# A change to a kernel

A Trainium2 kernel in raw Bass. Each change is traced through the code before it is run; then its result is given, and at the end why.

## The inputs

From the reference program:

~~~python
kernel_name = 'mk_vit_tower_d1_tok_img512_r4_a40001'
~~~

The reference program's inputs, by name, type and shape:

~~~text
x: float32 [16, 96, 96, 3]
L0_tok_conv_w: float32 [16, 16, 15, 128]
L0_tok_conv_b: float32 [128]
L0_tok_gamma: float32 [128]
L0_tok_beta: float32 [128]
L0_tok_dense_w: float32 [128, 128]
L0_tok_dense_b: float32 [128]
L0_attn_Wq: float32 [4, 128, 128]
L0_attn_Wk: float32 [4, 128, 128]
L0_attn_Wv: float32 [4, 128, 128]
L0_attn_rms_w: float32 [4, 8, 16]
L0_attn_Wo: float32 [4, 128, 128]
L0_attn_bo: float32 [4, 128]
L0_attn_diffw: float32 [4]
L0_attn_g_ffn: float32 [4, 128]
L0_attn_b_ffn: float32 [4, 128]
L0_attn_W1: float32 [4, 512, 128]
L0_attn_b1: float32 [4, 512]
L0_attn_W2: float32 [4, 128, 512]
L0_attn_b2: float32 [4, 128]
L0_attn_g_f: float32 [128]
L0_attn_b_f: float32 [128]
L0_ffn_switch_w: float32 [16, 128]
L0_ffn_switch_b: float32 [16]
L0_ffn_expert_w: float32 [16, 128, 128]
L0_ffn_expert_b: float32 [16, 128]
~~~

## The kernel

This version passes the check below. Parts that the changes do not touch are left out, as marked.

~~~python
from contextlib import ExitStack
import numpy as np
import concourse.bass as bass
from concourse import mybir
F32 = mybir.dt.float32
BF16 = mybir.dt.bfloat16
ALU = mybir.AluOpType
ACT = mybir.ActivationFunctionType
AX_X = mybir.AxisListType.X
IMGS, SIDE, CH, PATCH = 16, 96, 3, 16
GRID = SIDE // PATCH
SEQ = GRID * GRID
TOK = IMGS * SEQ
D = 128
LAYERS, HEADS, MLP, EXPERTS = 4, 8, 512, 16
EDIM = D // HEADS
FDIM = EDIM // 2
CAPACITY = int(1.2 * TOK / EXPERTS)
EPS_TOK, EPS_LN, EPS_RMS = 1e-3, 1e-5, 1.1920929e-07
PAIRS = IMGS // 2
HALF = TOK // 2
HPAIR = PAIRS // 2
CHUNK = 96
HCH = HALF // CHUNK
RCH = 2 * SEQ
HSUB = HEADS * 2 // 2
MC = MLP // D
WIN = PATCH + 2
RHO = 6
ROWG = WIN // RHO
KWIN = RHO * WIN
ROWPITCH = SIDE * CH + 48
TOKROWS = IMGS * GRID
C_IDENT, C_MEAN, C_SAMEIMG, C_SUMIMG = 0, 128, 256, 384
C_RMS, C_SUB, C_SELQ, C_CUM, C_ONE = 416, 418, 426, 462, 558
C_RANK, C_TOP, C_BOT, C_POW, C_END = 654, 670, 671, 672, 676
V_BO, V_G, V_B, V_B2, V_B1, V_RMS = 0, 4, 8, 12, 16, 32
V_CONVB, V_GAMMA, V_BETA, V_DENSEB, V_GF, V_BF, V_END = 40, 41, 42, 43, 44, 45, 46
L_BO, L_G, L_B, L_B2, L_B1, L_RMS, L_NDW, L_OMD, L_END = 0, 1, 2, 3, 4, 8, 12, 13, 14
# ... lines 40 to 59 left out
    def __init__(self, eng, sem):
        self.eng, self.sem, self.base, self.n = eng, sem, 0, 0
    def step(self, ins):
        self.n += 1
        ins.then_inc(self.sem, 1)
        self.eng.wait_ge(self.sem, self.base + self.n)
    def rebase(self, base):
        self.base, self.n = base, 0
DVE_BEFORE, DVE_LAYER = 6, 19
def vit_tower(nc, x, conv_w, conv_b, gamma, beta, dense_w, dense_b, Wq, Wk, Wv, rms_w, Wo, bo, diffw,
              g_ffn, b_ffn, W1, b1, W2, b2, g_f, b_f, switch_w, switch_b, expert_w, expert_b, consts, out):
    ctx = ExitStack()
    with ctx:
        def sb(name, shape, dt=F32):
            return ctx.enter_context(nc.sbuf_tensor(name, shape, dt))
        def sem(name):
            return ctx.enter_context(nc.semaphore(name))
        ps = ctx.enter_context(nc.psum_tensor("ps", [128, 8, 512], F32))
        cst = sb("cst", [128, C_END])
        ident = cst[:, C_IDENT:C_IDENT + 128]
        meanw = cst[:, C_MEAN:C_MEAN + 128]
# ... lines 81 to 88 left out
        lp = sb("lp", [128, L_END])
# ... lines 90 to 97 left out
        X = sb("X", [128, TOK])
        X1 = sb("X1", [128, TOK])
        H0 = sb("H0", [128, TOK])
        xc = sb("xc", [128, TOK])
        sq = sb("sq", [128, TOK])
        hn = sb("hn", [128, TOK])
        ms = sb("ms", [CHUNK, 2, 4])
        rs = sb("rs", [CHUNK, 2, 4])
        rmsb = sb("rmsb", [128, 2, HALF])
# ... lines 107 to 111 left out
        tWo = sb("tWo", [128, 2, 2, 128])
        tW1 = sb("tW1", [128, MC, 128])
        tW2 = sb("tW2", [128, MC, 128])
        b1e = sb("b1e", [128, MC])
# ... lines 116 to 128 left out
        osq = sb("osq", [128, 2, PAIRS, SEQ])
        xa = hn[:, :].rearrange("p (t n) -> p t n", t=2)
        gact = sb("gact", [128, 2, MC, HALF])
# ... lines 132 to 137 left out
        NCH = TOK // CHUNK
# ... lines 139 to 149 left out
        names = """in_x in_top in_bot in_w in_w4 in_c in_vec in_dense in_sw in_layer in_exp out_done
            halo_zero w_zero att_zero ximg_ok win_done xT_tr xT_cp_a xT_cp_v weff_done conv_done dense_done
            cstb_done vec_tr vcol_done params_done lp_done dvc
            ln_src ln_mean ln_cent ln_sq ln_stat ln_var ln_rs ln_rb h_done x_ready
            tr_qkv tr_wo tr_w1 tr_w2 wo_dup w_qkv w_o w_1 w_2 b1_ps b1_done
            qk_proj v_proj qk_ev v_ev q_sb k_sb qx_done kx_done sc_max sc_read nmax_done dmax_done scores_done exp_done pv_done
            o_done osq_done wo_ps rms_ps rms_ms rms_r rms_rb rms_sb ffn1 gelu_done ffn2
            sw_tr swT_done exp_tr exp_cp_a exp_cp_v lg_ps lg_done eg_done oh_done cum_ps route_done route_tr routeT_done
            mask_ps xm_done exp_ps rp_ps rp_sb y_done y_tr fin_a fin_v acopy""".split()
        S = {n: sem(n) for n in names}
        def half(t):
            return slice(HALF * t, HALF * t + HALF)
        def of_image(tokens, j):
            return tokens.rearrange("p (a j q) -> p a j q", j=2, q=SEQ)[:, :, j, :]
        def cols(bank, n, rows=slice(0, 128), at=0):
            return ps[rows, bank, at:at + n]
        SHIFTS = [(1, 1), (1, 0), (1, 2), (0, 1), (2, 1)]
        BANK_QKV = [(0, 1, 6), (4, 5, 7)]
        BANK_UP = [2, 3, 4, 5, 0, 1, 2, 3]
        NTR = ROWG * CH * 2
        def load_shifted(eng, g, landed):
            du, dv = SHIFTS[g]
            for r in range(RHO):
                a0 = 1 if r < du else 0
                i0 = RHO * a0 + r - du
                n = (PATCH - 1 - i0) // RHO + 1
                dst = wshift[WIN * r + dv:WIN * r + dv + PATCH, g, a0:a0 + n, :]
                src = conv_w[i0::RHO, :, CH * g:CH * g + CH, :].rearrange("i j c d -> j i (c d)")
                eng.dma_start(dst, src).then_inc(landed, 16)
        block = ctx.enter_context(nc.Block())
        @block.sync
# ... lines 181 to 193 left out
            def load_layer(l):
                for n, w in enumerate((Wq, Wk, Wv, Wo)):
                    sp.dma_start(nqkvo[:, n, :], w[bass.ds(l, 1), :, :].rearrange("l a b -> (l a) b")).then_inc(S["in_layer"], 16)
                sp.dma_start(nW1[:, :, :], W1[bass.ds(l, 1), :, :].rearrange("l (m p) d -> p (l m) d", p=128)).then_inc(S["in_layer"], 16)
                sp.dma_start(nW2[:, :, :], W2[bass.ds(l, 1), :, :].rearrange("l p (m k) -> p (l m) k", m=MC)).then_inc(S["in_layer"], 16)
# ... lines 199 to 208 left out
        def _(pool):
# ... lines 210 to 232 left out
            def power(n, t):
                pool.wait_ge(S["ln_var"], 2 * n + t + 1)
                nc.gpsimd.tensor_tensor(rs[:, t, 0:HCH], ms[:, t, 0:HCH], cst[0:CHUNK, C_POW:C_POW + HCH],
                                        ALU.pow).then_inc(S["ln_rs"], 1)
# ... lines 237 to 240 left out
            with pool.Fori(0, LAYERS) as l:
                pool.wait_ge(S["in_layer"], 96 * l + 96)
                ones_of_heads = cst[:, C_ONE:C_ONE + EDIM].rearrange("p (h e) -> p h e", h=1).broadcast_to([128, HEADS, EDIM])
                for j in range(2):
                    cols_of_heads = nqkvo[:, 3, :].rearrange("p (h e) -> p h e", e=EDIM)
                    nc.gpsimd.tensor_tensor(nWo2[:, :, :, j, :].rearrange("p s c e -> p (s c) e"),
                                            cols_of_heads, ones_of_heads, ALU.mult).then_inc(S["wo_dup"], 1)
                for p in range(PAIRS):
                    pool.wait_ge(S["nmax_done"], PAIRS * l + p + 1)
                    if p >= 2:
                        pool.wait_ge(S["scores_done"], PAIRS * l + p - 1)
                    nc.gpsimd.tensor_tensor(dmax[:, p % 2, :, :], selq_b.rearrange("p (a q) -> p a q", a=1).broadcast_to([128, 2 * HSUB, SEQ]),
                                            nmax[:, p % 2, :].rearrange("p (a q) -> p a q", q=1).broadcast_to([128, 2 * HSUB, SEQ]),
                                            ALU.mult).then_inc(S["dmax_done"], 1)
                for t in range(2):
                    pool.wait_ge(S["rms_ms"], 2 * l + t + 1)
                    nc.gpsimd.tensor_tensor(rs[0:RCH, t, 0:4], ms[0:RCH, t, 0:4], cst[0:RCH, C_POW:C_POW + 4],
                                            ALU.pow).then_inc(S["rms_r"], 1)
                for t in range(2):
                    power(l + 2, t)
            for n in (LAYERS + 2, LAYERS + 3):
                for t in range(2):
                    power(n, t)
        @block.scalar
        def _(act):
            act.wait_ge(S["in_c"], 16)
            act.wait_ge(S["in_top"], 16)
            act.wait_ge(S["in_bot"], 16)
            nc.scalar.activation(ximg[:, 0, :], ximg[:, 0, :], ACT.Copy, scale=cst[0:TOKROWS, C_TOP:C_TOP + 1]).then_inc(S["ximg_ok"], 1)
            nc.scalar.activation(ximg[:, WIN - 1, :], ximg[:, WIN - 1, :], ACT.Copy, scale=cst[0:TOKROWS, C_BOT:C_BOT + 1]).then_inc(S["ximg_ok"], 1)
            for g in range(0, NTR, 2):
                act.wait_ge(S["xT_tr"], g + 1)
                nc.scalar.copy(xT[:, g // 2, 0:3, :], cols(g % 6, 3 * TOKROWS, slice(0, KWIN)).rearrange("p (w n) -> p w n", w=3)).then_inc(S["xT_cp_a"], 1)
            act.wait_ge(S["vec_tr"], 1)
            nc.scalar.copy(vcol[:, :], cols(6, V_END, at=400)).then_inc(S["vcol_done"], 1)
            def square(n, t):
                act.wait_ge(S["ln_cent"], 2 * n + t + 1)
                nc.scalar.activation(sq[:, half(t)], xc[:, half(t)], ACT.Square).then_inc(S["ln_sq"], 1)
# ... lines 279 to 282 left out
            with act.Fori(0, LAYERS) as l:
# ... lines 284 to 289 left out
                for t in range(2):
# ... lines 291 to 296 left out
                    for j in range(2):
                        r = slice(64 * j, 64 * j + 64)
                        nc.scalar.copy(qdb[r, pr, :, j, 0:SEQ].rearrange("p a u q -> p u a q"), q_v[r])
                    act.wait_ge(S["k_sb"], 2 * l + t + 1)
                    for j in range(2):
                        r = slice(64 * j, 64 * j + 64)
                        last = nc.scalar.copy(kd[r, pr, :, j, 0:SEQ].rearrange("p a u q -> p u a q"), k_v[r])
                    last.then_inc(S["qk_ev"], 1)
                    act.wait_ge(S["v_proj"], 2 * l + t + 1)
                    for j in range(2):
                        r = slice(64 * j, 64 * j + SEQ)
                        last = nc.scalar.copy(vd[r, pr, :, j, :], cols(bv, 512, r).rearrange("p (a h e) -> p a h e", a=HPAIR, h=HEADS))
                    last.then_inc(S["v_ev"], 1)
                for p in range(PAIRS):
                    b = 2 + 2 * (p % 2)
                    act.wait_ge(S["scores_done"], PAIRS * l + p + 1)
                    if p >= 2:
                        act.wait_ge(S["pv_done"], PAIRS * l + p - 1)
                    nc.scalar.activation(pT[:, p % 2, :, :], ps[:, b:b + 2, 0:HALF], ACT.Exp,
                                         scale=float(FDIM) ** -0.5).then_inc(S["exp_done"], 1)
                    if p >= 2:
                        act.wait_ge(S["o_done"], PAIRS * l + p - 1)
                        nc.scalar.activation(osq[:, :, p - 2, :], o[:, :, p - 2, :], ACT.Square).then_inc(S["osq_done"], 1)
                for p in (PAIRS - 2, PAIRS - 1):
                    act.wait_ge(S["o_done"], PAIRS * l + p + 1)
                    nc.scalar.activation(osq[:, :, p, :], o[:, :, p, :], ACT.Square).then_inc(S["osq_done"], 1)
                for t in range(2):
                    act.wait_ge(S["rms_rb"], 2 * l + t + 1)
                    nc.scalar.copy(rmsb[:, t, :], cols(2 + t, HALF)).then_inc(S["rms_sb"], 1)
                for t in range(2):
                    square(l + 2, t)
                act.wait_ge(S["b1_done"], l + 1)
                for t in range(2):
                    for m in range(MC):
                        act.wait_ge(S["ffn1"], 2 * MC * l + MC * t + m + 1)
                        nc.scalar.activation(gact[:, t, m, :], cols(BANK_UP[MC * t + m], HALF), ACT.Gelu,
                                             bias=b1e[:, m:m + 1]).then_inc(S["gelu_done"], 1)
            for t in range(2):
                square(LAYERS + 2, t)
            act.wait_ge(S["sw_tr"], 1)
            nc.scalar.copy(swT[:, :], cols(0, EXPERTS)).then_inc(S["swT_done"], 1)
            for g in range(0, 4, 2):
                act.wait_ge(S["exp_tr"], g + 1)
                nc.scalar.copy(texp[:, 4 * g:4 * g + 4, :], cols(2 + g, 512)).then_inc(S["exp_cp_a"], 1)
            for t in range(2):
                square(LAYERS + 3, t)
            act.wait_ge(S["lg_done"], 1)
            nc.scalar.activation(eg[:, :, :], lg[:, :, :], ACT.Exp).then_inc(S["eg_done"], 1)
            act.wait_ge(S["rp_ps"], 1)
            nc.scalar.copy(rpb[:, :].rearrange("p (t n) -> p t n", t=2), ps[:, 0:2, 0:HALF]).then_inc(S["rp_sb"], 1)
            act.wait_ge(S["y_tr"], 1)
            nc.scalar.copy(fin[:, 0:HCH, :], cols(2, HCH * 128, slice(0, CHUNK))).then_inc(S["fin_a"], 1)
        @block.vector
        def _(dve):
# ... lines 351 to 368 left out
            for g in range(1, NTR, 2):
                dve.wait_ge(S["xT_tr"], g + 1)
                nc.vector.tensor_copy(xT[:, g // 2, 3:6, :], cols(g % 6, 3 * TOKROWS, slice(0, KWIN)).rearrange("p (w n) -> p w n", w=3)).then_inc(S["xT_cp_v"], 1)
            dve.wait_ge(S["in_w"], 16 * 4 * RHO)
            dve.wait_ge(S["in_w4"], 16 * RHO)
# ... lines 374 to 379 left out
            for t in range(2):
                dve.wait_ge(S["conv_done"], t + 1)
                nc.vector.tensor_scalar(X1[:, half(t)], cols(6 + t, HALF), vcol[:, V_CONVB:V_CONVB + 1], None, ALU.add).then_inc(S["ln_src"], 1)
            def center(n, t, src):
                dve.wait_ge(S["ln_mean"], 2 * n + t + 1)
                nc.vector.tensor_tensor(xc[:, half(t)], src[:, half(t)], cols(6 + t, HALF), ALU.subtract).then_inc(S["ln_cent"], 1)
            def variance(n, t, eps):
                dve.wait_ge(S["ln_stat"], 2 * n + t + 1)
                nc.vector.tensor_scalar(ms[:, t, 0:HCH], cols(6 + t, HCH, slice(0, CHUNK), 300), eps, None, ALU.add).then_inc(S["ln_var"], 1)
            for t in range(2):
                center(0, t, X1)
            for t in range(2):
                variance(0, t, EPS_TOK)
            for t in range(2):
                dve.wait_ge(S["ln_rb"], t + 1)
                chain.step(nc.vector.scalar_tensor_tensor(hn[:, half(t)], xc[:, half(t)], vcol[:, V_GAMMA:V_GAMMA + 1],
                                                          cols(6 + t, HALF), ALU.mult, ALU.mult))
                nc.vector.tensor_scalar(hn[:, half(t)], hn[:, half(t)], vcol[:, V_BETA:V_BETA + 1], None, ALU.add).then_inc(S["h_done"], 1)
            for t in range(2):
                dve.wait_ge(S["dense_done"], t + 1)
                nc.vector.tensor_scalar(H0[:, half(t)], cols(t, HALF), vcol[:, V_DENSEB:V_DENSEB + 1], None, ALU.add).then_inc(S["ln_src"], 1)
            nc.vector.tensor_copy(params[:, :, 0:4].rearrange("p l k -> p k l"), vcol[:, 0:16].rearrange("p (k l) -> p k l", k=4))
            nc.vector.tensor_copy(params[:, :, L_B1:L_B1 + MC], vcol[:, V_B1:V_B1 + 16].rearrange("p (l m) -> p l m", l=LAYERS))
# ... lines 403 to 416 left out
                nc.vector.tensor_tensor(X[:, half(t)], xc[:, half(t)], cols(6 + t, HALF), ALU.mult).then_inc(S["x_ready"], 1)
            assert chain.n == DVE_BEFORE, chain.n
            dve.wait_ge(S["params_done"], 1)
            with dve.Fori(0, LAYERS) as l:
# ... lines 421 to 429 left out
                def spread(t, queries, keys):
                    pr = slice(HPAIR * t, HPAIR * t + HPAIR)
                    for buf, src, done in ((qx, qS, queries), (kxb, kSb, keys)):
                        for a in done:
                            last = nc.vector.tensor_scalar(buf[:, pr, :, a, :].rearrange("p a u q -> p u a q"), src[:, t, :, :, :],
                                                           cst[:, C_SUB + a:C_SUB + a + 1], None, ALU.mult)
                            if a == HSUB - 1:
                                last.then_inc(S["qx_done" if buf is qx else "kx_done"], 1)
                def keys_bf16(t):
                    dve.wait_ge(S["qk_proj"], 2 * l + t + 1)
                    nc.vector.tensor_copy(kSb[:, t, :, :, :], cols(BANK_QKV[t][1], HALF).rearrange("p (u a q) -> p u a q", u=2, q=SEQ)).then_inc(S["k_sb"], 1)
                    dve.wait_ge(S["k_sb"], 2 * l + t + 1)
                def maxima(p):
                    dve.wait_ge(S["sc_max"], PAIRS * l + p + 1)
                    if p >= 2:
                        dve.wait_ge(S["dmax_done"], PAIRS * l + p - 1)
                    nc.vector.tensor_reduce(nmax[:, p % 2, :], ps[:, 0:2, 0:HALF].rearrange("p u (a k) -> p u a k", k=SEQ),
                                            AX_X, ALU.max, negate=True).then_inc(S["nmax_done"], 1)
                def normalize(p):
                    b = 6 + p % 2
                    dve.wait_ge(S["pv_done"], PAIRS * l + p + 1)
                    sums = cols(b, 144, at=144).rearrange("p (s i q) -> p s i q", s=2, i=2)
                    vals = cols(b, 144).rearrange("p (s i q) -> p s i q", s=2, i=2)
                    r, w = rden[:, p % 2], on[:, p % 2]
                    chain.step(nc.vector.reciprocal(r, sums))
                    chain.step(nc.vector.tensor_tensor(w, vals, r, ALU.mult))
                    nc.vector.scalar_tensor_tensor(o[:, :, p, :], w[:, :, 1, :], lp[:, L_NDW:L_NDW + 1], w[:, :, 0, :],
                                                   ALU.mult, ALU.add).then_inc(S["o_done"], 1)
                every = range(HSUB)
                keys_bf16(0)
                spread(0, (), every)
                dve.wait_ge(S["q_sb"], 2 * l + 1)
                spread(0, every, ())
                maxima(0)
                keys_bf16(1)
                dve.wait_ge(S["q_sb"], 2 * l + 2)
                maxima(1)
                spread(1, (), every)
# ... lines 468 to 473 left out
                maxima(4)
                spread(1, range(6, 8), ())
                normalize(2)
                for p in range(5, PAIRS):
                    maxima(p)
                    normalize(p - 2)
                normalize(PAIRS - 2)
                normalize(PAIRS - 1)
                for t in range(2):
                    dve.wait_ge(S["rms_ps"], 2 * l + t + 1)
                    nc.vector.tensor_scalar(ms[0:RCH, t, :], cols(t, 4, slice(0, RCH), 300), EPS_RMS, None, ALU.add).then_inc(S["rms_ms"], 1)
                dve.wait_ge(S["b1_ps"], l + 1)
                nc.vector.tensor_tensor(b1e[:, :], lp[:, L_B1:L_B1 + MC], cols(7, MC, at=400), ALU.add).then_inc(S["b1_done"], 1)
                for t in range(2):
                    dve.wait_ge(S["rms_sb"], 2 * l + t + 1)
                    dve.wait_ge(S["wo_ps"], 2 * l + t + 1)
                    chain.step(nc.vector.scalar_tensor_tensor(xa[:, t, :], rmsb[:, t, :], lp[:, L_OMD:L_OMD + 1], cols(t, HALF), ALU.mult, ALU.mult))
                    nc.vector.scalar_tensor_tensor(X1[:, half(t)], xa[:, t, :], lp[:, L_BO:L_BO + 1], X[:, half(t)],
                                                   ALU.add, ALU.add).then_inc(S["ln_src"], 1)
                for t in range(2):
                    center(l + 2, t, X1)
                for t in range(2):
                    variance(l + 2, t, EPS_LN)
                for t in range(2):
                    dve.wait_ge(S["ln_rb"], 2 * l + 4 + t + 1)
                    nc.vector.scalar_tensor_tensor(hn[:, half(t)], xc[:, half(t)], lp[:, L_G:L_G + 1], cols(6 + t, HALF),
                                                   ALU.mult, ALU.mult).then_inc(S["h_done"], 1)
                for t in range(2):
                    dve.wait_ge(S["ffn2"], 2 * l + t + 1)
                    ins = nc.vector.scalar_tensor_tensor(X[:, half(t)], cols(6 + t, HALF), lp[:, L_B2:L_B2 + 1], X1[:, half(t)],
                                                         ALU.add, ALU.add)
                    ins.then_inc(S["x_ready"], 1)
                assert chain.n == DVE_LAYER, chain.n
            chain.rebase(DVE_LAYER * LAYERS + DVE_BEFORE)
            n = LAYERS + 2
# ... lines 509 to 512 left out
            for t in range(2):
                dve.wait_ge(S["ln_rb"], 2 * n + t + 1)
                chain.step(nc.vector.scalar_tensor_tensor(hn[:, half(t)], xc[:, half(t)], vcol[:, V_GF:V_GF + 1], cols(6 + t, HALF),
                                                          ALU.mult, ALU.mult))
# ... lines 517 to 528 left out
                nc.vector.tensor_tensor(X[:, half(t)], xc[:, half(t)], cols(6 + t, HALF), ALU.mult).then_inc(S["x_ready"], 1)
            dve.wait_ge(S["lg_ps"], 1)
            dve.wait_ge(S["in_sw"], 48)
            def over(v):
                return v.rearrange("p (c e) -> p c e", e=1).broadcast_to([CHUNK, NCH, EXPERTS])
# ... lines 534 to 574 left out
        def _(pe):
            mm = nc.tensor.matmul
            def turn(dst, src, k):
                return nc.tensor.transpose(dst, src, ident[0:k, 0:k])
# ... lines 579 to 594 left out
                    ins = mm(cols(6 + t, HALF), wshift[:, 0, k // CH, D * (k % CH):D * (k % CH) + D],
                             xT[:, k, :, 48 * t:48 * t + 48].rearrange("p w n -> p n w"), start=(k == 0), stop=(k == ROWG * CH - 1))
                ins.then_inc(S["conv_done"], 1)
            def mean(n, t, src, ready, value):
                pe.wait_ge(ready, value)
                mm(cols(6 + t, HALF), meanw, src[:, half(t)], start=True, stop=True).then_inc(S["ln_mean"], 1)
            def stat(n, t):
                pe.wait_ge(S["ln_sq"], 2 * n + t + 1)
                for c in range(HCH):
                    ins = mm(cols(6 + t, 1, slice(0, CHUNK), 300 + c), sq[:, HALF * t + CHUNK * c:HALF * t + CHUNK * c + CHUNK],
                             meanw[:, 0:1], start=True, stop=True)
                ins.then_inc(S["ln_stat"], 1)
            def bcast(n, t):
                pe.wait_ge(S["ln_rs"], 2 * n + t + 1)
                for c in range(HCH):
                    ins = mm(cols(6 + t, CHUNK, at=CHUNK * c), rs[:, t, c:c + 1].broadcast_to([CHUNK, 128]), ident[0:CHUNK, 0:CHUNK],
                             start=True, stop=True)
                ins.then_inc(S["ln_rb"], 1)
            def norm(n, src, ready, value):
                for t in range(2):
                    mean(n, t, src, ready, value + t)
                for t in range(2):
                    stat(n, t)
                for t in range(2):
                    bcast(n, t)
# ... lines 620 to 627 left out
            with pe.Fori(0, LAYERS) as l:
# ... lines 629 to 636 left out
                for m in range(MC):
                    ins = turn(cols(2, 128, at=128 * m), nW1[:, m, :], 128)
                ins.then_inc(S["tr_w1"], 1)
                for m in range(MC):
                    ins = turn(cols(3, 128, at=128 * m), nW2[:, m, :], 128)
                ins.then_inc(S["tr_w2"], 1)
                pe.wait_ge(S["w_qkv"], l + 1)
                for t in range(2):
                    bq, bk, bv = BANK_QKV[t]
                    pe.wait_ge(S["x_ready"], 2 * l + t + 1)
                    if t == 1:
                        pe.wait_ge(S["w_o"], l + 1)
                    for b, n in ((bq, 0), (bk, 1)):
                        for u in range(2):
                            for j in range(2):
                                ins = mm(cols(b, HALF // 2, slice(64 * j, 64 * j + 64), HALF // 2 * u), tqkv[:, n, 64 * u:64 * u + 64],
                                         of_image(X[:, half(t)], j), start=True, stop=True)
                    ins.then_inc(S["qk_proj"], 1)
                    for a in range(HPAIR):
                        for j in range(2):
                            at = HALF * t + 2 * SEQ * a + SEQ * j
                            ins = mm(cols(bv, 128, slice(64 * j, 64 * j + SEQ), 128 * a), X[:, at:at + SEQ], tqkv[:, 2, :], start=True, stop=True)
                    ins.then_inc(S["v_proj"], 1)
                def approx(p):
                    t = p // HPAIR
                    pe.wait_ge(S["qk_ev"], 2 * l + t + 1)
                    pe.wait_ge(S["kx_done"], 2 * l + t + 1)
                    if p >= 1:
                        pe.wait_ge(S["nmax_done"], PAIRS * l + p)
                    for u in range(2):
                        ins = mm(cols(u, HALF), qdb[:, p, u, :, :].rearrange("p j q -> p (j q)"), kxb[:, p, u, :, :], start=True, stop=True)
                    ins.then_inc(S["sc_max"], 1)
                def scores(p):
                    b = 2 + 2 * (p % 2)
                    pe.wait_ge(S["qx_done"], 2 * l + p // HPAIR + 1)
                    if p == 0:
                        pe.wait_ge(S["w_1"], l + 1)
                        pe.wait_ge(S["w_2"], l + 1)
                    if p == 1:
                        pe.wait_ge(S["qk_ev"], 2 * l + 2)
                    if p >= 2:
                        pe.wait_ge(S["exp_done"], PAIRS * l + p - 1)
                    for u in range(2):
                        mm(cols(b + u, HALF), kd[:, p, u, :, :].rearrange("p j q -> p (j q)"), qx[:, p, u, :, :], start=True, stop=False)
                def less_max(p):
                    b = 2 + 2 * (p % 2)
                    pe.wait_ge(S["dmax_done"], PAIRS * l + p + 1)
                    for u in range(2):
                        ins = mm(cols(b + u, HALF), sameimg_b, dmax[:, p % 2, HSUB * u:HSUB * u + HSUB, :], start=False, stop=True)
                    ins.then_inc(S["scores_done"], 1)
                def values(p):
                    b = 6 + p % 2
                    pe.wait_ge(S["exp_done"], PAIRS * l + p + 1)
                    if p < 2:
                        pe.wait_ge(S["v_ev"], 2 * l + 2)
                    if p >= 2:
                        pe.wait_ge(S["o_done"], PAIRS * l + p - 1)
                    for h in range(HEADS):
                        u, c = h // 4, h % 4
                        w = pT[:, p % 2, u, 2 * SEQ * c:2 * SEQ * c + 2 * SEQ]
                        r = slice(32 * c, 32 * c + 32)
                        mm(cols(b, 2 * SEQ, r, 2 * SEQ * u), vd[:, p, h, :, :].rearrange("p j e -> p (j e)"), w, start=True, stop=True)
                        ins = mm(cols(b, 2 * SEQ, r, 144 + 2 * SEQ * u), cst[:, C_SUMIMG:C_SUMIMG + 32], w, start=True, stop=True)
                    ins.then_inc(S["pv_done"], 1)
                approx(0)
                for p in range(PAIRS):
                    scores(p)
                    if p + 1 < PAIRS:
                        approx(p + 1)
                    if p >= 1:
                        values(p - 1)
                    less_max(p)
                values(PAIRS - 1)
                for t in range(2):
                    pe.wait_ge(S["o_done"], PAIRS * l + HPAIR * t + HPAIR)
                    if t == 0:
                        pe.wait_ge(S["w_o"], l + 1)
                    for j in range(2):
                        for s in range(2):
                            ins = mm(of_image(cols(t, HALF), j), tWo[:, s, j, :],
                                     o[:, s, HPAIR * t:HPAIR * t + HPAIR, :].rearrange("p a q -> p (a q)"), start=(s == 0), stop=(s == 1))
                    ins.then_inc(S["wo_ps"], 1)
                    pe.wait_ge(S["osq_done"], PAIRS * l + HPAIR * t + HPAIR)
                    for c in range(2):
                        for s in range(2):
                            a = HPAIR * t + 2 * c
                            ins = mm(cols(t, 2, slice(0, RCH), 300 + 2 * c), osq[:, s, a:a + 2, :].rearrange("p a q -> p (a q)"),
                                     cst[:, C_RMS:C_RMS + 2], start=(s == 0), stop=(s == 1))
                    ins.then_inc(S["rms_ps"], 1)
                for m in range(MC):
                    ins = mm(cols(7, 1, at=400 + m), tW1[:, m, :], lp[:, L_B:L_B + 1], start=True, stop=True)
                ins.then_inc(S["b1_ps"], 1)
                for t in range(2):
                    pe.wait_ge(S["rms_r"], 2 * l + t + 1)
                    for j in range(2):
                        for c in range(2):
                            ins = mm(of_image(cols(2 + t, HALF), j)[:, 2 * c:2 * c + 2, :], rs[0:RCH, t, 2 * c + j:2 * c + j + 1].broadcast_to([RCH, 128]),
                                     ident[0:RCH, 0:RCH], start=True, stop=True)
                    ins.then_inc(S["rms_rb"], 1)
                pe.wait_ge(S["b1_done"], l + 1)
                norm(l + 2, X1, S["ln_src"], 2 * l + 5)
                for t in range(2):
                    pe.wait_ge(S["h_done"], 2 * l + 2 + t + 1)
                    for m in range(MC):
                        if t == 1 and m >= 2:
                            pe.wait_ge(S["gelu_done"], 2 * MC * l + m - 1)
                        mm(cols(BANK_UP[MC * t + m], HALF), tW1[:, m, :], hn[:, half(t)], start=True, stop=True).then_inc(S["ffn1"], 1)
                for t in range(2):
                    for m in range(MC):
                        pe.wait_ge(S["gelu_done"], 2 * MC * l + MC * t + m + 1)
                        ins = mm(cols(6 + t, HALF), tW2[:, m, :], gact[:, t, m, :], start=(m == 0), stop=(m == MC - 1))
                    ins.then_inc(S["ffn2"], 1)
            pe.wait_ge(S["in_exp"], 16)
            pe.wait_ge(S["in_sw"], 48)
            n = LAYERS + 2
# ... lines 752 to 787 left out
            def mask(e):
                b = 2 + 2 * (e % 2)
                if e >= 2:
                    pe.wait_ge(S["xm_done"], e - 1)
                for t in range(2):
                    ins = mm(cols(b + t, HALF), identb[0:EXPERTS + 2, e:e + 1].broadcast_to([EXPERTS + 2, 128]), routeTb[:, half(t)],
                             start=True, stop=True)
                ins.then_inc(S["mask_ps"], 1)
# ... lines 796 to 817 left out
_ORDER = ['x', 'L0_tok_conv_w', 'L0_tok_conv_b', 'L0_tok_gamma', 'L0_tok_beta', 'L0_tok_dense_w', 'L0_tok_dense_b',
# ... lines 819 to 821 left out
def kernel(**inputs):
# ... lines 823 to 826 left out
    for name in _ORDER + ['consts']:
        a = constants() if name == 'consts' else np.ascontiguousarray(inputs[name])
        arrays[f"in_{name}_dram"] = a
        args.append(nc.dram_tensor(f"in_{name}_dram", a.shape, mybir.dt.from_np(a.dtype), kind="ExternalInput").ap())
    args.append(nc.dram_tensor("out_0_dram", (IMGS, SEQ, D), F32, kind="ExternalOutput").ap())
# ... lines 832 to 835 left out
~~~

## The check

Each version is built for the chip and then run in the instruction-level simulator with its race detector on. The run must end, and the outputs must be finite and agree with the reference within bounds. A version can fail by a data race, a semaphore race, a deadlock, NaN or inf, wrong values, a read of memory that it has not written, or a refusal by the build. The simulator fills memory that was never written with NaN and refuses most reads of bytes that still belong to an earlier tile.

## Change 1, to the kernel above

~~~diff
--- before.py
+++ after.py
@@ -165,7 +165,11 @@
             return ps[rows, bank, at:at + n]
         SHIFTS = [(1, 1), (1, 0), (1, 2), (0, 1), (2, 1)]
         BANK_QKV = [(0, 1, 6), (4, 5, 7)]
-        BANK_UP = [2, 3, 4, 5, 0, 1, 2, 3]
+        BANK_VALUE = [6, 7, 6, 7, 6, 6, 6, 6]
+        BANK_NORM = [6, 7]
+        BANK_POST = [7, 0]
+        BANK_WO = [7, 1]
+        BANK_UP = [2, 3, 4, 5, 1, 2, 3, 4]
         NTR = ROWG * CH * 2
         def load_shifted(eng, g, landed):
             du, dv = SHIFTS[g]
@@ -245,19 +249,24 @@
                     cols_of_heads = nqkvo[:, 3, :].rearrange("p (h e) -> p h e", e=EDIM)
                     nc.gpsimd.tensor_tensor(nWo2[:, :, :, j, :].rearrange("p s c e -> p (s c) e"),
                                             cols_of_heads, ones_of_heads, ALU.mult).then_inc(S["wo_dup"], 1)
-                for p in range(PAIRS):
+                def diagonal(p):
                     pool.wait_ge(S["nmax_done"], PAIRS * l + p + 1)
                     if p >= 2:
                         pool.wait_ge(S["scores_done"], PAIRS * l + p - 1)
                     nc.gpsimd.tensor_tensor(dmax[:, p % 2, :, :], selq_b.rearrange("p (a q) -> p a q", a=1).broadcast_to([128, 2 * HSUB, SEQ]),
                                             nmax[:, p % 2, :].rearrange("p (a q) -> p a q", q=1).broadcast_to([128, 2 * HSUB, SEQ]),
                                             ALU.mult).then_inc(S["dmax_done"], 1)
-                for t in range(2):
+                def inverse_rms(t):
                     pool.wait_ge(S["rms_ms"], 2 * l + t + 1)
                     nc.gpsimd.tensor_tensor(rs[0:RCH, t, 0:4], ms[0:RCH, t, 0:4], cst[0:RCH, C_POW:C_POW + 4],
                                             ALU.pow).then_inc(S["rms_r"], 1)
-                for t in range(2):
-                    power(l + 2, t)
+                for p in range(PAIRS - 1):
+                    diagonal(p)
+                inverse_rms(0)
+                diagonal(PAIRS - 1)
+                power(l + 2, 0)
+                inverse_rms(1)
+                power(l + 2, 1)
             for n in (LAYERS + 2, LAYERS + 3):
                 for t in range(2):
                     power(n, t)
@@ -307,30 +316,47 @@
                         r = slice(64 * j, 64 * j + SEQ)
                         last = nc.scalar.copy(vd[r, pr, :, j, :], cols(bv, 512, r).rearrange("p (a h e) -> p a h e", a=HPAIR, h=HEADS))
                     last.then_inc(S["v_ev"], 1)
-                for p in range(PAIRS):
+                def exps(p):
                     b = 2 + 2 * (p % 2)
                     act.wait_ge(S["scores_done"], PAIRS * l + p + 1)
                     if p >= 2:
                         act.wait_ge(S["pv_done"], PAIRS * l + p - 1)
                     nc.scalar.activation(pT[:, p % 2, :, :], ps[:, b:b + 2, 0:HALF], ACT.Exp,
                                          scale=float(FDIM) ** -0.5).then_inc(S["exp_done"], 1)
-                    if p >= 2:
-                        act.wait_ge(S["o_done"], PAIRS * l + p - 1)
-                        nc.scalar.activation(osq[:, :, p - 2, :], o[:, :, p - 2, :], ACT.Square).then_inc(S["osq_done"], 1)
-                for p in (PAIRS - 2, PAIRS - 1):
+                def square_heads(p):
                     act.wait_ge(S["o_done"], PAIRS * l + p + 1)
                     nc.scalar.activation(osq[:, :, p, :], o[:, :, p, :], ACT.Square).then_inc(S["osq_done"], 1)
-                for t in range(2):
+                def copy_rms(t):
                     act.wait_ge(S["rms_rb"], 2 * l + t + 1)
-                    nc.scalar.copy(rmsb[:, t, :], cols(2 + t, HALF)).then_inc(S["rms_sb"], 1)
-                for t in range(2):
-                    square(l + 2, t)
+                    nc.scalar.copy(rmsb[:, t, :], cols(BANK_POST[t], HALF)).then_inc(S["rms_sb"], 1)
+                def gelu(t, m):
+                    act.wait_ge(S["ffn1"], 2 * MC * l + MC * t + m + 1)
+                    nc.scalar.activation(gact[:, t, m, :], cols(BANK_UP[MC * t + m], HALF), ACT.Gelu,
+                                         bias=b1e[:, m:m + 1]).then_inc(S["gelu_done"], 1)
+                exps(0)
+                exps(1)
+                for p in range(2, 5):
+                    exps(p)
+                    square_heads(p - 2)
+                square_heads(3)
+                exps(5)
+                square_heads(4)
+                copy_rms(0)
+                exps(6)
+                square_heads(5)
+                exps(7)
+                square_heads(6)
+                square(l + 2, 0)
+                square_heads(7)
+                copy_rms(1)
                 act.wait_ge(S["b1_done"], l + 1)
-                for t in range(2):
-                    for m in range(MC):
-                        act.wait_ge(S["ffn1"], 2 * MC * l + MC * t + m + 1)
-                        nc.scalar.activation(gact[:, t, m, :], cols(BANK_UP[MC * t + m], HALF), ACT.Gelu,
-                                             bias=b1e[:, m:m + 1]).then_inc(S["gelu_done"], 1)
+                gelu(0, 0)
+                gelu(0, 1)
+                square(l + 2, 1)
+                gelu(0, 2)
+                gelu(0, 3)
+                for m in range(MC):
+                    gelu(1, m)
             for t in range(2):
                 square(LAYERS + 2, t)
             act.wait_ge(S["sw_tr"], 1)
@@ -380,12 +406,12 @@
             for t in range(2):
                 dve.wait_ge(S["conv_done"], t + 1)
                 nc.vector.tensor_scalar(X1[:, half(t)], cols(6 + t, HALF), vcol[:, V_CONVB:V_CONVB + 1], None, ALU.add).then_inc(S["ln_src"], 1)
-            def center(n, t, src):
+            def center(n, t, src, bank=BANK_NORM):
                 dve.wait_ge(S["ln_mean"], 2 * n + t + 1)
-                nc.vector.tensor_tensor(xc[:, half(t)], src[:, half(t)], cols(6 + t, HALF), ALU.subtract).then_inc(S["ln_cent"], 1)
-            def variance(n, t, eps):
+                nc.vector.tensor_tensor(xc[:, half(t)], src[:, half(t)], cols(bank[t], HALF), ALU.subtract).then_inc(S["ln_cent"], 1)
+            def variance(n, t, eps, bank=BANK_NORM):
                 dve.wait_ge(S["ln_stat"], 2 * n + t + 1)
-                nc.vector.tensor_scalar(ms[:, t, 0:HCH], cols(6 + t, HCH, slice(0, CHUNK), 300), eps, None, ALU.add).then_inc(S["ln_var"], 1)
+                nc.vector.tensor_scalar(ms[:, t, 0:HCH], cols(bank[t], HCH, slice(0, CHUNK), 300), eps, None, ALU.add).then_inc(S["ln_var"], 1)
             for t in range(2):
                 center(0, t, X1)
             for t in range(2):
@@ -446,7 +472,7 @@
                     nc.vector.tensor_reduce(nmax[:, p % 2, :], ps[:, 0:2, 0:HALF].rearrange("p u (a k) -> p u a k", k=SEQ),
                                             AX_X, ALU.max, negate=True).then_inc(S["nmax_done"], 1)
                 def normalize(p):
-                    b = 6 + p % 2
+                    b = BANK_VALUE[p]
                     dve.wait_ge(S["pv_done"], PAIRS * l + p + 1)
                     sums = cols(b, 144, at=144).rearrange("p (s i q) -> p s i q", s=2, i=2)
                     vals = cols(b, 144).rearrange("p (s i q) -> p s i q", s=2, i=2)
@@ -474,35 +500,43 @@
                 maxima(4)
                 spread(1, range(6, 8), ())
                 normalize(2)
-                for p in range(5, PAIRS):
-                    maxima(p)
-                    normalize(p - 2)
-                normalize(PAIRS - 2)
-                normalize(PAIRS - 1)
-                for t in range(2):
+                maxima(5)
+                normalize(3)
+                maxima(6)
+                normalize(4)
+                maxima(7)
+                def mean_square(t):
                     dve.wait_ge(S["rms_ps"], 2 * l + t + 1)
-                    nc.vector.tensor_scalar(ms[0:RCH, t, :], cols(t, 4, slice(0, RCH), 300), EPS_RMS, None, ALU.add).then_inc(S["rms_ms"], 1)
+                    nc.vector.tensor_scalar(ms[0:RCH, t, :], cols(BANK_POST[t], 4, slice(0, RCH), 300), EPS_RMS, None, ALU.add).then_inc(S["rms_ms"], 1)
+                def add_attention(t):
+                    dve.wait_ge(S["rms_sb"], 2 * l + t + 1)
+                    dve.wait_ge(S["wo_ps"], 2 * l + t + 1)
+                    chain.step(nc.vector.scalar_tensor_tensor(xa[:, t, :], rmsb[:, t, :], lp[:, L_OMD:L_OMD + 1], cols(BANK_WO[t], HALF), ALU.mult, ALU.mult))
+                    nc.vector.scalar_tensor_tensor(X1[:, half(t)], xa[:, t, :], lp[:, L_BO:L_BO + 1], X[:, half(t)],
+                                                   ALU.add, ALU.add).then_inc(S["ln_src"], 1)
+                def scale_norm(t):
+                    dve.wait_ge(S["ln_rb"], 2 * l + 4 + t + 1)
+                    nc.vector.scalar_tensor_tensor(hn[:, half(t)], xc[:, half(t)], lp[:, L_G:L_G + 1], cols(BANK_POST[t], HALF),
+                                                   ALU.mult, ALU.mult).then_inc(S["h_done"], 1)
                 dve.wait_ge(S["b1_ps"], l + 1)
                 nc.vector.tensor_tensor(b1e[:, :], lp[:, L_B1:L_B1 + MC], cols(7, MC, at=400), ALU.add).then_inc(S["b1_done"], 1)
-                for t in range(2):
-                    dve.wait_ge(S["rms_sb"], 2 * l + t + 1)
-                    dve.wait_ge(S["wo_ps"], 2 * l + t + 1)
-                    chain.step(nc.vector.scalar_tensor_tensor(xa[:, t, :], rmsb[:, t, :], lp[:, L_OMD:L_OMD + 1], cols(t, HALF), ALU.mult, ALU.mult))
-                    nc.vector.scalar_tensor_tensor(X1[:, half(t)], xa[:, t, :], lp[:, L_BO:L_BO + 1], X[:, half(t)],
-                                                   ALU.add, ALU.add).then_inc(S["ln_src"], 1)
-                for t in range(2):
-                    center(l + 2, t, X1)
-                for t in range(2):
-                    variance(l + 2, t, EPS_LN)
-                for t in range(2):
-                    dve.wait_ge(S["ln_rb"], 2 * l + 4 + t + 1)
-                    nc.vector.scalar_tensor_tensor(hn[:, half(t)], xc[:, half(t)], lp[:, L_G:L_G + 1], cols(6 + t, HALF),
-                                                   ALU.mult, ALU.mult).then_inc(S["h_done"], 1)
+                mean_square(0)
+                normalize(5)
+                add_attention(0)
+                normalize(6)
+                center(l + 2, 0, X1, BANK_POST)
+                normalize(7)
+                variance(l + 2, 0, EPS_LN, BANK_POST)
+                mean_square(1)
+                scale_norm(0)
+                add_attention(1)
+                center(l + 2, 1, X1, BANK_POST)
+                variance(l + 2, 1, EPS_LN, BANK_POST)
+                scale_norm(1)
                 for t in range(2):
                     dve.wait_ge(S["ffn2"], 2 * l + t + 1)
-                    ins = nc.vector.scalar_tensor_tensor(X[:, half(t)], cols(6 + t, HALF), lp[:, L_B2:L_B2 + 1], X1[:, half(t)],
-                                                         ALU.add, ALU.add)
-                    ins.then_inc(S["x_ready"], 1)
+                    nc.vector.scalar_tensor_tensor(X[:, half(t)], cols(6 + t, HALF), lp[:, L_B2:L_B2 + 1], X1[:, half(t)],
+                                                   ALU.add, ALU.add).then_inc(S["x_ready"], 1)
                 assert chain.n == DVE_LAYER, chain.n
             chain.rebase(DVE_LAYER * LAYERS + DVE_BEFORE)
             n = LAYERS + 2
@@ -595,19 +629,19 @@
                     ins = mm(cols(6 + t, HALF), wshift[:, 0, k // CH, D * (k % CH):D * (k % CH) + D],
                              xT[:, k, :, 48 * t:48 * t + 48].rearrange("p w n -> p n w"), start=(k == 0), stop=(k == ROWG * CH - 1))
                 ins.then_inc(S["conv_done"], 1)
-            def mean(n, t, src, ready, value):
+            def mean(n, t, src, ready, value, bank=BANK_NORM):
                 pe.wait_ge(ready, value)
-                mm(cols(6 + t, HALF), meanw, src[:, half(t)], start=True, stop=True).then_inc(S["ln_mean"], 1)
-            def stat(n, t):
+                mm(cols(bank[t], HALF), meanw, src[:, half(t)], start=True, stop=True).then_inc(S["ln_mean"], 1)
+            def stat(n, t, bank=BANK_NORM):
                 pe.wait_ge(S["ln_sq"], 2 * n + t + 1)
                 for c in range(HCH):
-                    ins = mm(cols(6 + t, 1, slice(0, CHUNK), 300 + c), sq[:, HALF * t + CHUNK * c:HALF * t + CHUNK * c + CHUNK],
+                    ins = mm(cols(bank[t], 1, slice(0, CHUNK), 300 + c), sq[:, HALF * t + CHUNK * c:HALF * t + CHUNK * c + CHUNK],
                              meanw[:, 0:1], start=True, stop=True)
                 ins.then_inc(S["ln_stat"], 1)
-            def bcast(n, t):
+            def bcast(n, t, bank=BANK_NORM):
                 pe.wait_ge(S["ln_rs"], 2 * n + t + 1)
                 for c in range(HCH):
-                    ins = mm(cols(6 + t, CHUNK, at=CHUNK * c), rs[:, t, c:c + 1].broadcast_to([CHUNK, 128]), ident[0:CHUNK, 0:CHUNK],
+                    ins = mm(cols(bank[t], CHUNK, at=CHUNK * c), rs[:, t, c:c + 1].broadcast_to([CHUNK, 128]), ident[0:CHUNK, 0:CHUNK],
                              start=True, stop=True)
                 ins.then_inc(S["ln_rb"], 1)
             def norm(n, src, ready, value):
@@ -685,12 +719,12 @@
                         ins = mm(cols(b + u, HALF), sameimg_b, dmax[:, p % 2, HSUB * u:HSUB * u + HSUB, :], start=False, stop=True)
                     ins.then_inc(S["scores_done"], 1)
                 def values(p):
-                    b = 6 + p % 2
+                    b = BANK_VALUE[p]
                     pe.wait_ge(S["exp_done"], PAIRS * l + p + 1)
                     if p < 2:
                         pe.wait_ge(S["v_ev"], 2 * l + 2)
                     if p >= 2:
-                        pe.wait_ge(S["o_done"], PAIRS * l + p - 1)
+                        pe.wait_ge(S["o_done"], PAIRS * l + p - (1 if BANK_VALUE[p - 1] != BANK_VALUE[p] else 0))
                     for h in range(HEADS):
                         u, c = h // 4, h % 4
                         w = pT[:, p % 2, u, 2 * SEQ * c:2 * SEQ * c + 2 * SEQ]
@@ -698,54 +732,86 @@
                         mm(cols(b, 2 * SEQ, r, 2 * SEQ * u), vd[:, p, h, :, :].rearrange("p j e -> p (j e)"), w, start=True, stop=True)
                         ins = mm(cols(b, 2 * SEQ, r, 144 + 2 * SEQ * u), cst[:, C_SUMIMG:C_SUMIMG + 32], w, start=True, stop=True)
                     ins.then_inc(S["pv_done"], 1)
-                approx(0)
-                for p in range(PAIRS):
-                    scores(p)
-                    if p + 1 < PAIRS:
-                        approx(p + 1)
-                    if p >= 1:
-                        values(p - 1)
-                    less_max(p)
-                values(PAIRS - 1)
-                for t in range(2):
-                    pe.wait_ge(S["o_done"], PAIRS * l + HPAIR * t + HPAIR)
-                    if t == 0:
-                        pe.wait_ge(S["w_o"], l + 1)
-                    for j in range(2):
-                        for s in range(2):
-                            ins = mm(of_image(cols(t, HALF), j), tWo[:, s, j, :],
-                                     o[:, s, HPAIR * t:HPAIR * t + HPAIR, :].rearrange("p a q -> p (a q)"), start=(s == 0), stop=(s == 1))
-                    ins.then_inc(S["wo_ps"], 1)
+                def mean_squares(t):
                     pe.wait_ge(S["osq_done"], PAIRS * l + HPAIR * t + HPAIR)
                     for c in range(2):
                         for s in range(2):
                             a = HPAIR * t + 2 * c
-                            ins = mm(cols(t, 2, slice(0, RCH), 300 + 2 * c), osq[:, s, a:a + 2, :].rearrange("p a q -> p (a q)"),
+                            ins = mm(cols(BANK_POST[t], 2, slice(0, RCH), 300 + 2 * c), osq[:, s, a:a + 2, :].rearrange("p a q -> p (a q)"),
                                      cst[:, C_RMS:C_RMS + 2], start=(s == 0), stop=(s == 1))
                     ins.then_inc(S["rms_ps"], 1)
+                def rms_bcast(t):
+                    pe.wait_ge(S["rms_r"], 2 * l + t + 1)
+                    for j in range(2):
+                        for c in range(2):
+                            ins = mm(of_image(cols(BANK_POST[t], HALF), j)[:, 2 * c:2 * c + 2, :], rs[0:RCH, t, 2 * c + j:2 * c + j + 1].broadcast_to([RCH, 128]),
+                                     ident[0:RCH, 0:RCH], start=True, stop=True)
+                    ins.then_inc(S["rms_rb"], 1)
+                def project_out(t):
+                    pe.wait_ge(S["o_done"], PAIRS * l + HPAIR * t + HPAIR)
+                    if t == 0:
+                        pe.wait_ge(S["rms_sb"], 2 * l + 1)
+                    for j in range(2):
+                        for s in range(2):
+                            ins = mm(of_image(cols(BANK_WO[t], HALF), j), tWo[:, s, j, :],
+                                     o[:, s, HPAIR * t:HPAIR * t + HPAIR, :].rearrange("p a q -> p (a q)"), start=(s == 0), stop=(s == 1))
+                    ins.then_inc(S["wo_ps"], 1)
+                def up(t, m):
+                    pe.wait_ge(S["h_done"], 2 * l + 2 + t + 1)
+                    if t == 1 and m >= 1:
+                        pe.wait_ge(S["gelu_done"], 2 * MC * l + m)
+                    mm(cols(BANK_UP[MC * t + m], HALF), tW1[:, m, :], hn[:, half(t)], start=True, stop=True).then_inc(S["ffn1"], 1)
+                def down(t, m):
+                    if m == 0:
+                        pe.wait_ge(S["o_done"], PAIRS * l + PAIRS)
+                    pe.wait_ge(S["gelu_done"], 2 * MC * l + MC * t + m + 1)
+                    ins = mm(cols(6 + t, HALF), tW2[:, m, :], gact[:, t, m, :], start=(m == 0), stop=(m == MC - 1))
+                    if m == MC - 1:
+                        ins.then_inc(S["ffn2"], 1)
+                approx(0)
+                for p in range(5):
+                    scores(p)
+                    approx(p + 1)
+                    if p >= 1:
+                        values(p - 1)
+                    less_max(p)
+                scores(5)
+                approx(6)
+                values(4)
+                less_max(5)
+                scores(6)
                 for m in range(MC):
                     ins = mm(cols(7, 1, at=400 + m), tW1[:, m, :], lp[:, L_B:L_B + 1], start=True, stop=True)
                 ins.then_inc(S["b1_ps"], 1)
-                for t in range(2):
-                    pe.wait_ge(S["rms_r"], 2 * l + t + 1)
-                    for j in range(2):
-                        for c in range(2):
-                            ins = mm(of_image(cols(2 + t, HALF), j)[:, 2 * c:2 * c + 2, :], rs[0:RCH, t, 2 * c + j:2 * c + j + 1].broadcast_to([RCH, 128]),
-                                     ident[0:RCH, 0:RCH], start=True, stop=True)
-                    ins.then_inc(S["rms_rb"], 1)
-                pe.wait_ge(S["b1_done"], l + 1)
-                norm(l + 2, X1, S["ln_src"], 2 * l + 5)
-                for t in range(2):
-                    pe.wait_ge(S["h_done"], 2 * l + 2 + t + 1)
-                    for m in range(MC):
-                        if t == 1 and m >= 2:
-                            pe.wait_ge(S["gelu_done"], 2 * MC * l + m - 1)
-                        mm(cols(BANK_UP[MC * t + m], HALF), tW1[:, m, :], hn[:, half(t)], start=True, stop=True).then_inc(S["ffn1"], 1)
-                for t in range(2):
-                    for m in range(MC):
-                        pe.wait_ge(S["gelu_done"], 2 * MC * l + MC * t + m + 1)
-                        ins = mm(cols(6 + t, HALF), tW2[:, m, :], gact[:, t, m, :], start=(m == 0), stop=(m == MC - 1))
-                    ins.then_inc(S["ffn2"], 1)
+                mean_squares(0)
+                approx(7)
+                values(5)
+                less_max(6)
+                rms_bcast(0)
+                scores(7)
+                project_out(0)
+                values(6)
+                less_max(7)
+                mean(l + 2, 0, X1, S["ln_src"], 2 * l + 5, BANK_POST)
+                values(7)
+                stat(l + 2, 0, BANK_POST)
+                project_out(1)
+                mean_squares(1)
+                bcast(l + 2, 0, BANK_POST)
+                rms_bcast(1)
+                for m in range(MC):
+                    up(0, m)
+                mean(l + 2, 1, X1, S["ln_src"], 2 * l + 6, BANK_POST)
+                down(0, 0)
+                stat(l + 2, 1, BANK_POST)
+                down(0, 1)
+                down(0, 2)
+                bcast(l + 2, 1, BANK_POST)
+                down(0, 3)
+                for m in range(MC):
+                    up(1, m)
+                for m in range(MC):
+                    down(1, m)
             pe.wait_ge(S["in_exp"], 16)
             pe.wait_ge(S["in_sw"], 48)
             n = LAYERS + 2
~~~

### Trace

1. The hunks in order.
- Constants: `BANK_VALUE` [6,7,6,7,6,6,6,6], `BANK_NORM` [6,7], `BANK_POST` [7,0], `BANK_WO` [7,1]. `BANK_UP` becomes 2,3,4,5 then 1,2,3,4.
- Pool: `inverse_rms(0)` goes between `diagonal(6)` and `diagonal(7)`, then `power(0)`, `inverse_rms(1)`, `power(1)`.
- ACT: exps, head squares, `copy_rms`, `square` and gelu are interleaved.
- DVE: `center` and `variance` take a bank; the tail of the layer is interleaved; `b1e` is computed after `maxima(7)`.
- PE: `mean`, `stat` and `bcast` take a bank. `values` has a new `o_done` wait. The loop tail is reordered, b1 moves after `scores(6)`, and the PE wait on `b1_done` goes.

2. Do the tail waits form a cycle? Take l=0.
- PE: `values(4)` needs o_done 3 and exp_done 5, and `scores(6)` needs exp_done 5. `mean_squares(0)` needs osq_done 4 from `square_heads(3)`, which needs o_done 4 from `normalize(3)`; pv_done 4 is already given.
- `approx(7)` needs nmax_done 7. `values(5)` needs exp_done 6 and o_done 5.
- `rms_bcast(0)` needs rms_r 1. Pool reaches it after `diagonal(6)`, and DVE's `mean_square(0)` comes after `maxima(7)`, whose sc_max 8 PE has already issued.
- `project_out(0)` needs rms_sb 1; ACT reaches `copy_rms(0)` after `square_heads(4)`.
- `values(6)` needs o_done 6 and exp_done 7, both reachable. `less_max(7)` needs dmax_done 8, after `inverse_rms(0)`.
No cycle up to here.

3. The second half of the tail.
- `mean(2,0)` waits ln_src 5: four increments before the loop plus `add_attention(0)`.
- `values(7)` needs o_done 7 (`normalize(6)`) and exp_done 8. `stat` needs the `square(l+2, 0)` that ACT does after `square_heads(6)`.
- `project_out(1)` needs o_done 8, and `mean_squares(1)` needs osq_done 8. `bcast(0)` needs `power(0)`, after DVE `variance` 0.
- `rms_bcast(1)` needs `mean_square(1)`, then Pool `inverse_rms(1)`.
- `up(0,m)` needs h_done 3: two before the loop plus `scale_norm(0)`. `mean(2,1)` needs ln_src 6, fed by `copy_rms(1)`.
- `stat` 1 needs `square` 1, which ACT does after two gelus whose `up` calls are issued. `down(0,2)` needs gelu 3, which ACT reaches.
The order closes without deadlock. The last layer has the same offsets, with l=3.

4. SBUF reuse.
- `xa` aliases `hn`. `add_attention(1)` writes half 1 while `up(0,m)` reads half 0, so they are disjoint.
- `rs[:,0]` is rewritten by `power(0)`. That waits on ln_var, which follows `mean(0)`, which PE issues after `rms_bcast(0)` has read rs and finished, because `project_out(0)` and ln_src come between.
- `ms[:,0]` is rewritten by `variance`, after Pool's rms_r had to be seen.
- `b1e` is written after the previous layer's gelus, through `ffn2` and `x_ready`.
- `chain` still takes 16 steps from `normalize` and 2 from `add_attention`; the rest of 19 lies in unchanged lines.

5. Banks 0 to 5 in the tail.
- `project_out(1)` in bank 1 and `mean_squares(1)` in bank 0 follow dmax_done 8, hence `maxima(7)`.
- `mean(1)` in bank 0 follows rms_sb 2 through ln_src 6. `up(1,0)` in bank 1 follows h_done 4, hence `add_attention(1)`.
- `up(1,1)` in bank 2 waits for gelu_done 1, `up(1,2)` in bank 3 for 2, and `up(1,3)` in bank 4 for 3. `up(0,m)` follows exp_done 8.
These close.

6. Bank 6. `values(5)` to `values(7)` share it and wait for o_done p, so the previous `normalize` is complete. `down(0,0)` waits for o_done 8. `values(4)` waits for o_done 3, the last reader of bank 6 (p=2). Closed.

7. Bank 7 with the removed b1_done wait: can PE write bank 7 while DVE reads `cols(7, MC, at=400)`? The read follows `maxima(7)`, hence sc_max 8, and PE issued `mean_squares(0)` before `approx(7)`; matmuls complete in order. The next write, `rms_bcast(0)`, needs rms_r 1, whose `mean_square(0)` comes after the `b1e` read. `mean_squares` clears only flags, not the data at 400. Closed.

8. Bank 7 before that: what orders the new b1 matmuls, `mm(cols(7, 1, at=400 + m), ...)`, after `normalize(3)`? It reads bank 7, since `BANK_VALUE[3]` is 7: `reciprocal(r, sums)` and the product with `vals`, columns 0 to 287. PE's waits before b1, for l=0:
- `approx(6)`: nmax_done 6, which is `maxima(5)`. DVE runs `maxima(5)` and then `normalize(3)`, so this is too early.
- `values(4)`: `BANK_VALUE[3] != BANK_VALUE[4]`, so o_done 3, only `normalize(2)`.
- `less_max(5)`: dmax_done 6, where Pool waits nmax_done 6 and scores_done 4. Neither covers `normalize(3)`.
- `scores(6)`: exp_done 5. ACT does `exps(4)` before `square_heads(3)`, so o_done 4 is not implied.
The first PE wait that implies o_done 4 is osq_done 4 in `mean_squares(0)`, one statement after b1.

9. Does this matter when the columns differ (400 to 403 against 0 to 287)? By bytes there is no overlap. The Trainium skill's page on PSUM says that TensorE writing and VectorE reading one bank and quadrant at once collide even at disjoint columns, and that guarding must be by bank × quadrant. The b1 output spans 128 partitions, so every quadrant is shared. The earlier code ran b1 only after o_done 8, with no such gap.

10. Would the two meet in time? After `maxima(5)`, DVE needs two short operations of 144 columns on bank 7, while PE must wait for Pool's 576-element product before `less_max(5)`. By usual durations DVE finishes first, so a check of actual overlap might stay silent. A check of ordering per bank would report it, as no semaphore covers the pair.

11. Weighing. Deadlock, stale data and value errors found no opening, and the arithmetic is unchanged. The single fault is the unordered same-bank pair of b1 on PE and `normalize(3)` on DVE, present in every layer. The forecast is a PSUM bank race, with doubt because the bytes are disjoint and the timing is favourable.

Verdict before the run: it fails with a data race (chance of passing: 42 in 100).

### Result

The version failed with a data race.

~~~text
PsumBankConflict: PSUM bank conflict (core 0): PE WRITE(ps) and the earlier DVE READ(ps) both use PSUM bank 7, partitions 0-31, and nothing orders them: the earlier instruction is DVE instruction #120 and engine PE is only synchronized with DVE instructions through #118.
Prior Instruction I-668 : DVE TensorTensor wait:S[dvc]>=R[DVE_tmp_665] out=[dt.float32@on_set+144:[[288, 128], [1, 144]]] in=[dt.float32@ps_set+3584:[[4096, 128], [1, 144]], dt.float32@rden_set+144:[[288, 128], [1, 144]]] op=AluOpType.mult  update:S[dvc]++1
Current Instruction I-1310 :  PE Matmult out=[dt.float32@ps_set+3984:[[4096, 128], [1, 1]]] in=[dt.float32@lp_set+2:[[14, 128], [1, 1]], dt.float32@tW1_set:[[512, 128], [1, 128]]] start_tensor_calc=True stop_tensor_calc=True tile_size=(128, 128) tile_position=(0, 0) 
~~~

## Trying a fix

Step 8 found this fault. The PE Matmult is the first b1 matmul, in bank 7 at column 400. DVE instruction #120 is the 144-column product of `normalize(3)`, while PE is ordered only through #118. PE must see `o_done` 8l+4 before b1.

~~~diff
--- before.py
+++ after.py
@@ -781,4 +781,5 @@
                 less_max(5)
                 scores(6)
+                pe.wait_ge(S["o_done"], PAIRS * l + HPAIR)
                 for m in range(MC):
                     ins = mm(cols(7, 1, at=400 + m), tW1[:, m, :], lp[:, L_B:L_B + 1], start=True, stop=True)
~~~

The fourth `o_done` of the layer follows both bank 7 reads of `normalize(3)`, so all b1 matmuls are ordered. No cycle arises: `normalize(3)` needs `pv_done` 4 and, through `maxima(5)`, `sc_max` 6, both issued by PE earlier. Later increments come from DVE in order, so the count is safe. The other printed bank handovers close on a recount. The remaining risk is a fault hidden behind this one, perhaps against a left-out line. Chance of passing: 88 in 100.

The patched version passed the check.

The run confirms that `o_done` 8l+4 orders the b1 matmuls behind the reads of `normalize(3)`; the patched version was not run on a chip. The patch cures the fault. It gives up only the overlap of b1 with the end of `normalize(3)`, since `mean_squares(0)` next waits for osq_done, which already implies that count. Issuing b1 after `mean_squares(0)` and before `approx(7)` is another place to mend, not run.

## Why change 1 failed

The PSUM page of the Trainium skill gives the rule that decides the case: engines are kept apart by bank × quadrant, even at disjoint columns. Before the change, o_done 8, awaited by the output projection ahead of b1, protected these lines. By the same page a chip raises a collision error with wrong reads if the two overlap in time; whether they would is not run.

The trace in hindsight. The forecast of the trace was right. Steps 8 and 9 decided it and hold: the list of PE waits, and the rule for disjoint columns. Step 10 rested on a guess about durations; the result shows that the checker objects to the missing order, not to measured overlap. Step 4's remainder of the 19 `chain` steps lay in left-out lines. The patched version passed with one added wait, so the check found no second fault behind the first.

To carry over. When PE work on a PSUM bank is moved earlier, list every wait before its new place and check that together they imply completion of every earlier DVE or ACT access, read or write, to the same bank and quadrants, even where the columns are disjoint.
